# Second-norm gamma and beta moved from row-layout elementwise ops into the transposed evacuations, with the routed-row buffer written and recycled by the vector engine

A Trainium2 kernel in raw Bass, reviewed for correctness before it was run.

## The reference

~~~python
import numpy as np
import jax
import jax.numpy as jnp
def _softmax(x, axis=-1):
    return jax.nn.softmax(x, axis=axis)
def _gelu(x):
    return jax.nn.gelu(x, approximate=True)
def _silu(x):
    return jax.nn.silu(x)
def _sigmoid(x):
    return jax.nn.sigmoid(x)
def _layernorm(x, axis=-1, eps=1e-05):
    m = jnp.mean(x, axis=axis, keepdims=True)
    v = jnp.var(x, axis=axis, keepdims=True)
    return (x - m) / jnp.sqrt(v + eps)
def _scatter_add(tgt, idx, src, axis=0):
    return tgt.at[idx].add(src)
def _segment_sum(src, seg, n):
    return jax.ops.segment_sum(src, seg, n)
kernel_name = 'mk_seq_preln_d1_jaxref_r8_f1b352'
def setup_inputs(seed: int=0):
    np.random.seed(seed)
    _w = jnp.asarray
    def _L0_attn_setup():
        import jax, jax.numpy as jnp
        import numpy as np
        import math
        S = 128
        EPS = 1e-05
        def _rope_seq(x):
            B, L, two, s = x.shape
            half = s // 2
            pos = jnp.arange(L, dtype=jnp.float32)[:, None]
            inv_freq = 10000.0 ** (jnp.arange(half, dtype=jnp.float32) / half)
            sinusoid = pos[..., None] * inv_freq[None, None, :]
            sin = jnp.sin(sinusoid)
            cos = jnp.cos(sinusoid)
            x1, x2 = jnp.split(x, 2, axis=-1)
            return jnp.concatenate([x1 * cos - x2 * sin, x2 * cos + x1 * sin], axis=-1)
        key = jax.random.key(seed)
        ks = jax.random.split(key, 8)
        B, L, D = (8, 128, 128)
        E = 2 * D
        x = jax.random.normal(ks[0], (B, L, D), dtype=jnp.float32)
        g = jnp.ones((1,), dtype=jnp.float32)
        uv_w = jax.random.normal(ks[1], (2 * E + S, D), dtype=jnp.float32) * 0.02
        gamma = jax.random.uniform(ks[2], (2, S), dtype=jnp.float32)
        beta = jax.random.uniform(ks[3], (2, S), dtype=jnp.float32)
        w_rel = jax.random.uniform(ks[4], (2 * L - 1,), dtype=jnp.float32)
        o_w = jax.random.normal(ks[5], (D, E), dtype=jnp.float32) * 0.02
        res_scale = jnp.ones((D,), dtype=jnp.float32)
        return {'x': x, 'g': g, 'uv_w': uv_w, 'gamma': gamma, 'beta': beta, 'w_rel': w_rel, 'o_w': o_w, 'res_scale': res_scale}
    _L0_attn_in = _L0_attn_setup()
    def _L0_ffn_setup():
        import jax, jax.numpy as jnp
        import numpy as np
        B, S, H, F, E, K = (4, 512, 128, 512, 8, 2)
        LN_EPS = 1e-05
        key = jax.random.key(seed)
        kx, kr, k1, k2 = jax.random.split(key, 4)
        x = jax.random.normal(kx, (B, S, H), dtype=jnp.float32)
        gamma = jnp.ones((H,), jnp.float32)
        beta = jnp.zeros((H,), jnp.float32)
        Wr = jax.random.normal(kr, (H, E), jnp.float32) * 0.02
        br = jnp.zeros((E,), jnp.float32)
        W1 = jax.random.normal(k1, (E, H, F), jnp.float32) * (1.0 / np.sqrt(H))
        b1 = jnp.zeros((E, F), jnp.float32)
        W2 = jax.random.normal(k2, (E, F, H), jnp.float32) * (1.0 / np.sqrt(F))
        b2 = jnp.zeros((E, H), jnp.float32)
        return {'x': x, 'gamma': gamma, 'beta': beta, 'Wr': Wr, 'br': br, 'W1': W1, 'b1': b1, 'W2': W2, 'b2': b2}
    _L0_ffn_in = _L0_ffn_setup()
    _d = {'L0_attn_x': _L0_attn_in['x'], 'L0_attn_g': _L0_attn_in['g'], 'L0_attn_uv_w': _L0_attn_in['uv_w'], 'L0_attn_gamma': _L0_attn_in['gamma'], 'L0_attn_beta': _L0_attn_in['beta'], 'L0_attn_w_rel': _L0_attn_in['w_rel'], 'L0_attn_o_w': _L0_attn_in['o_w'], 'L0_attn_res_scale': _L0_attn_in['res_scale'], 'L0_ffn_gamma': _L0_ffn_in['gamma'], 'L0_ffn_beta': _L0_ffn_in['beta'], 'L0_ffn_Wr': _L0_ffn_in['Wr'], 'L0_ffn_br': _L0_ffn_in['br'], 'L0_ffn_W1': _L0_ffn_in['W1'], 'L0_ffn_b1': _L0_ffn_in['b1'], 'L0_ffn_W2': _L0_ffn_in['W2'], 'L0_ffn_b2': _L0_ffn_in['b2']}
    _x0 = _d['L0_attn_x']
    _d['L0_attn_x'] = jax.random.normal(jax.random.fold_in(jax.random.key(seed), 1), (8, 512, 128), dtype=_x0.dtype)
    del _x0
    return _d
def reference(L0_attn_x, L0_attn_g, L0_attn_uv_w, L0_attn_gamma, L0_attn_beta, L0_attn_w_rel, L0_attn_o_w, L0_attn_res_scale, L0_ffn_gamma, L0_ffn_beta, L0_ffn_Wr, L0_ffn_br, L0_ffn_W1, L0_ffn_b1, L0_ffn_W2, L0_ffn_b2):
    def _L0_attn_ref(x, g, uv_w, gamma, beta, w_rel, o_w, res_scale):
        import jax, jax.numpy as jnp
        import numpy as np
        import math
        S = 128
        EPS = 1e-05
        def _rope_seq(x):
            B, L, two, s = x.shape
            half = s // 2
            pos = jnp.arange(L, dtype=jnp.float32)[:, None]
            inv_freq = 10000.0 ** (jnp.arange(half, dtype=jnp.float32) / half)
            sinusoid = pos[..., None] * inv_freq[None, None, :]
            sin = jnp.sin(sinusoid)
            cos = jnp.cos(sinusoid)
            x1, x2 = jnp.split(x, 2, axis=-1)
            return jnp.concatenate([x1 * cos - x2 * sin, x2 * cos + x1 * sin], axis=-1)
        B, L, D = x.shape
        E = (uv_w.shape[0] - S) // 2
        sqrt_s = math.sqrt(S)
        norm = jnp.linalg.norm(x, axis=-1, keepdims=True) * D ** (-0.5)
        xn = x / jnp.maximum(norm, EPS) * g
        uv = jax.nn.silu(xn @ uv_w.T)
        u = uv[..., :E]
        v = uv[..., E:2 * E]
        base = uv[..., 2 * E:]
        base = base[:, :, None, :] * gamma[None, None] + beta
        base = _rope_seq(base)
        q = base[:, :, 0]
        k = base[:, :, 1]
        qk = jnp.einsum('bis,bjs->bij', q, k)
        idx = jnp.arange(L)[None, :] - jnp.arange(L)[:, None] + (L - 1)
        qk = qk + w_rel[idx][None]
        kernel = jnp.square(jax.nn.relu(qk / sqrt_s))
        out = u * jnp.einsum('bij,bje->bie', kernel, v)
        out = out @ o_w.T
        return x * res_scale + out
    def _L0_ffn_ref(x, gamma, beta, Wr, br, W1, b1, W2, b2):
        import jax, jax.numpy as jnp
        import numpy as np
        B, S, H, F, E, K = (4, 512, 128, 512, 8, 2)
        LN_EPS = 1e-05
        residual = x
        mu = jnp.mean(x, axis=-1, keepdims=True)
        var = jnp.var(x, axis=-1, keepdims=True)
        xn = (x - mu) * jax.lax.rsqrt(var + LN_EPS) * gamma + beta
        probs = jax.nn.softmax(xn @ Wr + br, axis=-1)
        scores, idx = jax.lax.top_k(probs, K)
        def expert_fn(w):
            W1_e, b1_e, W2_e, b2_e = w
            return jax.nn.relu(xn @ W1_e + b1_e) @ W2_e + b2_e
        full = jax.lax.map(expert_fn, (W1, b1, W2, b2))
        full = jnp.moveaxis(full, 0, 2)
        c = jnp.einsum('ef,efh->eh', jax.nn.relu(b1), W2) + b2
        c_total = c.sum(axis=0)
        sel_full = jnp.take_along_axis(full, idx[..., None], axis=2)
        c_sel = c[idx]
        output = jnp.sum(scores[..., None] * (sel_full - c_sel + c_total), axis=2)
        return residual + output
    x = L0_attn_x
    x = x + _L0_attn_ref(_layernorm(x, axis=-1), L0_attn_g, L0_attn_uv_w, L0_attn_gamma, L0_attn_beta, L0_attn_w_rel, L0_attn_o_w, L0_attn_res_scale)
    x = x + _L0_ffn_ref(_layernorm(x, axis=-1), L0_ffn_gamma, L0_ffn_beta, L0_ffn_Wr, L0_ffn_br, L0_ffn_W1, L0_ffn_b1, L0_ffn_W2, L0_ffn_b2)
    return x
_drawn_inputs = setup_inputs
def setup_inputs(seed=0):
    import zlib
    import numpy as np
    out = dict(_drawn_inputs(seed))
    spreads = {'L0_attn_res_scale': (1.0, 0.2),
     'L0_ffn_gamma': (1.0, 0.2),
     'L0_ffn_beta': (0.0, 0.1),
     'L0_ffn_br': (0.0, 0.1),
     'L0_ffn_b1': (0.0, 0.1),
     'L0_ffn_b2': (0.0, 0.1)}
    factors = {}
    for name, (base, spread) in spreads.items():
        noise = np.random.default_rng([zlib.crc32(name.encode()), seed]).standard_normal(out[name].shape)
        drawn = base * np.exp(spread * noise) if base else spread * noise
        out[name] = jnp.asarray(drawn.astype(out[name].dtype))
    for name, factor in factors.items():
        out[name] = (out[name] * factor).astype(out[name].dtype)
    return out
~~~

## The kernel before

This version passed the check below.

Parts that the change does not touch are left out, as marked.

~~~python
import concourse.bass as bass
from concourse import mybir
from contextlib import ExitStack
BATCH, L, D, S, E = 8, 512, 128, 128, 256
NE, F, TOPK = 8, 512, 2
P = 128
T = L // P
NT = BATCH * T
ROWS = BATCH * L
REGION = ROWS + P
SLOTS = NE * REGION + P
NSLOT = 8
NBLK = -(-(ROWS * TOPK // P + NE - 1) // NSLOT) * NSLOT
RW = D + 2
NOWHERE = ROWS * TOPK + 808
EPS = 1e-5
POOL0, ROPE, SOFT, TOP, POS = 16, 3, 8, 3, 8
TAIL_AT, TAB = 2, 16
HALF = S // 2
PARTS = ((0, 0), (0, 1), (1, 0))
FIN_DVE, FIN_POOL = (0, 1, 3, 5, 7), (2, 4, 6)
WROW = F + D + T
def build_layer(nc, x, g, uv_w, gamma, beta, w_rel, o_w, res_scale, ffn_gamma, ffn_beta,
                Wr, br, W1, b1, W2, b2, rope_cos, rope_sin, out):
    f32, f32r, u32, i32 = mybir.dt.float32, mybir.dt.float32r, mybir.dt.uint32, mybir.dt.int32
    ALU = mybir.AluOpType
    ACT = mybir.ActivationFunctionType
    AX = mybir.AxisListType.X
    slots = nc.dram_tensor("slots", [SLOTS, RW], f32).ap()
    y2 = nc.dram_tensor("y2", [ROWS * TOPK, D], f32).ap()
    w_long = nc.dram_tensor("w_long", [1, 2 * L - 1], f32).ap()
    NREL = w_rel.shape[1]
    ctx = ExitStack()
    with ctx:
        def sb(name, shape, dt=f32):
            return ctx.enter_context(nc.sbuf_tensor(name, shape, dt))
        def sem(name):
            return ctx.enter_context(nc.semaphore(name))
        def ps(name, shape):
            return ctx.enter_context(nc.psum_tensor(name, shape, f32))
        B_xT, B_m = ps("B_xT", [P, 512]), ps("B_m", [P, 512])
        B_uv, B_S, B_o = ps("B_uv", [P, 1024]), ps("B_S", [P, 2, 512]), ps("B_o", [P, 1024])
        B_T = (B_xT[:, 0:P], B_m[:, 0:P])
# ... lines 44 to 54 left out
        blk128 = sb("blk128", [P, NBLK])
        dest = sb("dest", [P, TOPK, T])
        zrow = sb("zrow", [P, RW])
        uvw_raw = sb("uvw_raw", [P, 5, D])
        ow_raw = sb("ow_raw", [P, E])
        uvT = sb("uvT", [P, 2, 5 * P], f32r)
        owT = sb("owT", [P, 2, D])
        G = sb("G", [P, 2, 7 * P], f32r)
        ident_r = sb("ident_r", [P, P], f32r)
        gb = sb("gb", [P, 2, 2])
        g_half = sb("g_half", [P, 2])
        g_col = sb("g_col", [P, 1])
        cosT = sb("cosT", [P, L])
        sinT = sb("sinT", [P, L])
        res_rep = sb("res_rep", [P, D])
        fg_rep = sb("fg_rep", [P, D])
        fb_rep = sb("fb_rep", [P, D])
        br_rep = sb("br_rep", [P, NE])
        wr_sb = sb("wr_sb", [P, NE])
        W1s = sb("W1s", [P, NE, WROW])
        W2s = sb("W2s", [P, NE * F])
        b2_rep = sb("b2_rep", [P, NE, D])
        b1_rows = sb("b1_rows", [NE * T, P])
        b1T = sb("b1T", [P, NE * T])
        c_sum = sb("c_sum", [P, D])
        d_b1 = W1s[:, :, F:]
# ... lines 81 to 109 left out
        K = sb("K", [P, T, L])
        go = sb("go", [P, 2, L])
        x1 = sb("x1", [P, T, D])
        st2 = sb("st2", [P, T, 6])
        mv2 = sb("mv2", [P, T, 2])
        pw2 = sb("pw2", [P, 2, T])
        rs2 = sb("rs2", [P, 2, T])
        sc2 = sb("sc2", [P, T])
        mr2 = sb("mr2", [P, T])
        xs2 = sb("xs2", [P, T, D])
        xg2 = sb("xg2", [P, T, D])
        rows = sb("rows", [P, 2, TOPK, T, RW])
        xnT = sb("xnT", [P, L])
        lg = sb("lg", [P, T, NE])
        mx = sb("mx", [P, T])
        lm = sb("lm", [P, T, NE])
        ex = sb("ex", [P, T, NE])
        sm = sb("sm", [P, T])
        ri = sb("ri", [P, T])
        pr = sb("pr", [P, T, NE])
        p8 = sb("p8", [P, T, 8])
        i8 = sb("i8", [P, T, 8], u32)
        idf = sb("idf", [P, TOPK, T])
        pick = sb("pick", [P, TOPK, T, NE])
        sel = sb("sel", [P, T, NE], f32r)
        ssum = sb("ssum", [P, NE])
# ... lines 136 to 138 left out
        pe = sb("pe", [P, T, NE])
        prod = sb("prod", [P, TOPK, T, NE])
        posf = sb("posf", [P, TOPK * T])
        pos = sb("pos", [P, 2, TOPK * T], u32)
        cnt = sb("cnt", [P, NE])
        cnt_i = sb("cnt_i", [P, NE], i32)
# ... lines 145 to 158 left out
        xb = sb("xb", [P, NSLOT, RW])
        xbT = sb("xbT", [P, 2, P])
        hT = K[:, 0:2, :]
        W1c = [b[:, :, :].rearrange("p k l -> p (k l)")[:, 0:WROW] for b in (t1, t2, qk, s_rel)]
        yd = sb("yd", [P, 2, D])
        yb = u2[:, 0, :].rearrange("p (n d) -> p n d", n=NSLOT)
        fin = [w[:, b * L * TOPK:(b + 1) * L * TOPK].rearrange("p (t k d) -> p t k d", t=T, k=TOPK)
               for w in (W1s[:, :, :].rearrange("p e w -> p (e w)"), W2s) for b in range(BATCH // 2)]
        s_dve0, s_act0 = sem("setup_dve_step"), sem("table_loaded")
        s_ld_uvw, s_ld_b1, s_ld_small, s_ld_skew = sem("uvw_loaded"), sem("b1_loaded"), sem("small_loaded"), sem("skew_loaded")
        s_w_row, s_ld_rope, s_ld_rep, s_ld_w = sem("bias_row_filled"), sem("rope_loaded"), sem("rep_loaded"), sem("experts_loaded")
        s_pool0 = sem("pool_constants")
        s_wT_ps, s_wT = sem("weights_transposed_psum"), sem("weights_transposed")
        s_gh = sem("g_half_ready")
        s_b1_ps, s_b1, s_c_ps, s_c = sem("b1T_ps"), sem("b1T_ready"), sem("c_ps"), sem("c_step")
        x_loaded = sem("x_loaded")
        ln1_step, ln1_var, ln1_rstd = sem("ln1_step"), sem("ln1_var"), sem("ln1_rstd")
        mr1_ready, rg_ready, xs_ready, z_ready, res_step = sem("mr1_ready"), sem("rg_ready"), sem("xs_ready"), sem("z_ready"), sem("res_step")
        xT_ps, xT_ready, xT_split = sem("xT_ps"), sem("xT_ready"), sem("xT_split")
        proj_ps, tanh_done, silu_done = sem("proj_ps"), sem("tanh_done"), sem("silu_done")
        scaled, rope_step = sem("base_scaled"), sem("rope_step")
        s_ps, k_step = sem("scores_ps"), sem("k_step")
        av_ps, gated, ow_ps, x1_ready = sem("av_ps"), sem("gated"), sem("ow_ps"), sem("x1_ready")
        ln2_step, ln2_var, ln2_rstd = sem("ln2_step"), sem("ln2_var"), sem("ln2_rstd")
        sc2_ready, xs2_ready, acc_ready = sem("sc2_ready"), sem("xs2_ready"), sem("acc_ready")
        xn_step, xn_copied = sem("xn_step"), sem("xn_copied")
        xnT_ps, xnT_ready, logit_ps = sem("xnT_ps"), sem("xnT_ready"), sem("logit_ps")
        soft_step, exp_done = sem("softmax_step"), sem("exp_done")
        top_step, prefix_ps, pos_step = sem("top_step"), sem("prefix_ps"), sem("pos_step")
        scattered = sem("scattered")
        cnt_ps, tab_step, tails = sem("count_ps"), sem("table_step"), sem("tails_zeroed")
        blk_loaded = [sem(f"blk_loaded{n}") for n in range(NSLOT)]
        blk_stored = [sem(f"blk_stored{n}") for n in range(NSLOT)]
        xbT_ps, xbT_ready = sem("xbT_ps"), sem("xbT_ready")
        h_ps, h_ready = sem("h_ps"), sem("h_ready")
        W1c_ready = sem("W1c_ready")
# ... lines 195 to 198 left out
        takes_wait = {e.engine: sem(f"takes_wait_{n}") for n, e in
                      enumerate((nc.vector, nc.gpsimd, nc.sync, nc.scalar))}
        block = ctx.enter_context(nc.Block())
        def after(eng, s, value):
            if not isinstance(value, int) or value > 0:
                eng.wait_ge(s, value)
        def tok(b):
            return bass.ds(b * T, T)
        def apart(eng):
            eng.sem_inc(takes_wait[eng.engine], 1)
        def pipeline(eng):
            def at(t):
                return [b if 0 <= b < BATCH else None for b in (t + 2, t + 1, t, t - 1)] + [t]
            for t in range(-2, BATCH + 1):
                yield at(t)
        def over_blocks(eng, first):
            for n in range(first, NBLK + 2):
                yield n, n
        def slot_count(n, m):
            return 16 * (m // NSLOT + 1) + 16 // NSLOT * (n - m)
        def add_choices(eng, batches, step):
            eng.wait_ge(acc_ready, BATCH)
            for count, b in enumerate(batches):
                eng.wait_ge(fin_loaded[b], 16)
                a = acc[:, b * T:(b + 1) * T, :]
                eng.tensor_tensor(a, a, fin[b][:, :, 0, :], ALU.add).then_inc(step, 1)
                eng.wait_ge(step, 2 * count + 1)
                eng.tensor_tensor(a, a, fin[b][:, :, 1, :], ALU.add).then_inc(step, 1)
        def rows_of(eng, b, q):
            eng.wait_ge(xs2_ready, b + 1)
            eng.tensor_tensor(xg2[:, :, :], xs2[:, :, :], fg_rep[:, :].unsqueeze(1).broadcast_to([P, T, D]),
                              ALU.mult).then_inc(xn_step, 1)
            eng.wait_ge(xn_step, 2 * b + 1)
            eng.tensor_tensor(rows[:, q % 2, 0, :, 0:D], xg2[:, :, :],
                              fb_rep[:, :].unsqueeze(1).broadcast_to([P, T, D]), ALU.add).then_inc(xn_step, 1)
        def zero_tails(eng, experts):
            for e in experts:
                row = eng.value_load(tail_pos[0:1, e:e + 1], min_val=0, max_val=SLOTS - 2 * P)
                eng.dma_start(slots[bass.ds(row, P), :], zrow[:, :]).then_inc(tails, 16)
        @block.sync
        def _(sp):
            def load_x(b):
                if b > 0:
                    sp.wait_ge(x_loaded, 16 * b)
# ... lines 243 to 246 left out
            sp.dma_start(b1_rows[:, :], b1.rearrange("e (c p) -> (e c) p", p=P)).then_inc(s_ld_b1, 16)
            load_x(1)
            sp.wait_ge(s_w_row, 1)
            sp.dma_start(w_long, w_row[:, :]).then_inc(s_ld_skew, 16)
            sp.dma_start(cosT[:, :], rope_cos).then_inc(s_ld_rope, 16)
            sp.dma_start(sinT[:, :], rope_sin).then_inc(s_ld_rope, 16)
            sp.wait_ge(s_ld_skew, 32)
            sp.dma_start(w_skew[:, :], bass.AP(tensor=w_long.tensor, offset=0,
                                               ap=[[1, P], [1, 7 * P]])).then_inc(s_ld_skew, 16)
            for rep, vector in ((res_rep, res_scale), (fg_rep, ffn_gamma), (fb_rep, ffn_beta), (br_rep, br)):
                sp.dma_start(rep[:, :], vector.partition_broadcast(P)).then_inc(s_ld_rep, 16)
            load_x(2)
            sp.dma_start(W1s[:, :, 0:F],
                         W1.rearrange("e h f -> h e f")).then_inc(s_ld_w, 16)
            sp.dma_start(W2s[:, :].rearrange("p (e c d) -> p e c d", e=NE, c=T),
                         W2.rearrange("e (c p) d -> p e c d", p=P)).then_inc(s_ld_w, 16)
            for b in range(3, BATCH):
                load_x(b)
            sp.dma_start(b2_rep[:, :, :].rearrange("p e d -> p (e d)"),
# ... lines 266 to 275 left out
            first_rows = [row_of(n) for n in range(NSLOT)]
            sp.wait_ge(scattered, 16 * TOPK * T * BATCH)
            sp.wait_ge(tails, 16 * (NE + 1))
            for n in range(NSLOT):
# ... lines 280 to 290 left out
            for b in range(BATCH):
                sp.dma_start(fin[b].rearrange("p t k d -> p t (k d)"), y2[b * L * TOPK:(b + 1) * L * TOPK, :].rearrange(
                    "(t p k) d -> p t (k d)", p=P, k=TOPK)).then_inc(fin_loaded[b], 16)
            for count, b in enumerate(FIN_POOL):
                sp.wait_ge(fin_pool_step, 2 * count + 2)
# ... lines 296 to 298 left out
        def _(pool):
# ... lines 300 to 328 left out
            def residual(b, q):
                pool.wait_ge(z_ready, b + 1)
                pool.tensor_tensor(z[:, q % 2], z[:, q % 2], res_rep[:, :].unsqueeze(1).broadcast_to([P, T, D]),
                                   ALU.mult).then_inc(res_step, 1)
                pool.wait_ge(res_step, 2 * b + 1)
                after(pool, x1_ready, b)
                pool.tensor_tensor(res[:, :, :], z[:, q % 2], x_all[:, tok(b), :], ALU.add).then_inc(res_step, 1)
            def ln2_pow(b):
                pool.wait_ge(ln2_var, b + 1)
                pool.tensor_tensor(rs2[:, :, :], pw2[:, :, :],
                                   minus_half[:, :].rearrange("p (a t) -> p a t", a=2),
                                   ALU.pow).then_inc(ln2_rstd, 1)
            def scatter(b, q):
                pool.wait_ge(pos_step, POS * (b + 1))
                pool.wait_ge(xn_copied, b + 1)
                apart(pool)
                for k in range(TOPK):
                    for t in range(T):
                        c = k * T + t
                        pool.indirect_dma_start(
                            out=slots, out_offset=bass.IndirectOffsetOnAxis(ap=pos[:, q % 2, c:c + 1], axis=0),
                            in_=rows[:, q % 2, k, t, :], in_offset=None).then_inc(scattered, 16)
            for n, p, a, r, q in pipeline(pool):
                if a is not None:
                    residual(a, q)
                if r is not None:
                    ln2_pow(r)
                if n is not None:
                    ln1_pow(n)
                if n is not None and p is None:
                    pool.wait_ge(s_ld_rep, 16 * 4)
                if r is not None and a is not None:
                    rows_of(pool, r, q + 1)
                if r is not None and not (isinstance(r, int) and r == 0):
                    scatter(r - 1, q)
                if r is not None and a is not None and not (isinstance(r, int) and r == 0):
                    pool.wait_ge(scattered, 16 * TOPK * T * r)
                    apart(pool)
            scatter(BATCH - 1, BATCH - 1)
            def put(n, k):
                pool.wait_ge(y_ready, n + 1)
                apart(pool)
                pool.indirect_dma_start(
                    out=y2, out_offset=bass.IndirectOffsetOnAxis(ap=xb[:, k, D:D + 1].bitcast(u32), axis=0),
                    in_=yb[:, k, :], in_offset=None, bounds_check=ROWS * TOPK - 1,
                    oob_is_err=False).then_inc(blk_stored[k], 16)
            for q in range(NBLK // NSLOT):
# ... lines 376 to 378 left out
        @block.scalar
        def _(act):
            act.dma_start(w_row[:, 0:NREL], w_rel).then_inc(s_ld_skew, 16)
            act.dma_start(ow_raw[:, :], o_w).then_inc(s_ld_uvw, 16)
            with nc.allow_non_contiguous_dma(reason="512 words, once"):
                for n, w in enumerate((gamma, beta)):
                    act.dma_start(gb[:, n, :], w.rearrange("k s -> s k")).then_inc(s_ld_small, 16)
                act.dma_start(g_col[:, :], g.partition_broadcast(P)).then_inc(s_ld_small, 16)
                act.dma_start(wr_sb[:, :], Wr).then_inc(s_ld_small, 16)
            act.wait_ge(s_pool0, POOL0)
            nc.scalar.activation(xnT[:, 0:1], ones[:, 0:1], ACT.Tanh).then_inc(s_act0, 1)
            def evac_xT(b, q):
                act.wait_ge(xT_ps, b + 1)
                after(act, proj_ps, 3 * b - 3)
                nc.scalar.activation(xT[:, q % 2, 0, :], B_xT[:, :], ACT.Copy).then_inc(xT_ready, 1)
            def tanh(b, n):
                th, ps = ((th_b, B_xT), (th_u, B_uv), (th_v, B_uv))[n]
                act.wait_ge(proj_ps, 3 * b + n + 1)
                after(act, silu_done, 3 * b + n - 2)
                nc.scalar.activation(th[:, :], ps[:, :], ACT.Tanh, scale=0.5).then_inc(tanh_done, 1)
            def evac_xnT(b):
                act.wait_ge(xnT_ps, b + 1)
                after(act, logit_ps, b)
                nc.scalar.activation(xnT[:, :], B_m[:, :], ACT.Copy).then_inc(xnT_ready, 1)
            def exps(b):
                act.wait_ge(soft_step, SOFT * b + 3)
                nc.scalar.activation(ex[:, :, :], lm[:, :, :], ACT.Exp).then_inc(exp_done, 1)
            def tile_affine(outs, ins, scale, bias):
                for t in range(T):
                    last = nc.scalar.activation(outs(t), ins(t), ACT.Identity, bias=bias[:, t:t + 1],
                                                scale=scale[:, t:t + 1])
                return last
            def scaled_x(b):
                act.wait_ge(rg_ready, 2 * b + 2)
                after(act, xT_ps, b)
                apart(act)
                tile_affine(lambda t: xs[:, t, :], lambda t: x_all[:, bass.ds(b * T + t, 1), :].rearrange("p a d -> p (a d)"),
                            rg, mrg).then_inc(xs_ready, 1)
            def first_norm(b, q):
                act.wait_ge(mr1_ready, b + 1)
                after(act, res_step, 2 * b - 2)
                apart(act)
                tile_affine(lambda t: z[:, q % 2, t, :], lambda t: x_all[:, bass.ds(b * T + t, 1), :].rearrange("p a d -> p (a d)"),
                            rs1[:, 0, :], mr1).then_inc(z_ready, 1)
# ... lines 423 to 430 left out
            def scale_base(b):
# ... lines 432 to 434 left out
                for k in range(2):
                    nc.scalar.activation(gbase[:, k, :], base2[:, :], ACT.Identity, bias=gb[:, 1, k:k + 1],
                                         scale=g_half[:, k:k + 1]).then_inc(scaled, 1)
            def swap_base(b, lo, hi):
                act.wait_ge(scaled, 4 * b + 2)
                nc.scalar.activation(gswap[lo:lo + HALF, :, :], gbase[hi:hi + HALF, :, :], ACT.Copy).then_inc(scaled, 1)
            def residual_of_ffn(b):
                act.wait_ge(sc2_ready, b + 1)
                tile_affine(lambda t: acc[:, bass.ds(b * T + t, 1), :].rearrange("p a d -> p (a d)"),
                            lambda t: x1[:, t, :], sc2, mr2).then_inc(acc_ready, 1)
            def copy_rows(b, q):
                act.wait_ge(xn_step, 2 * b + 2)
                nc.scalar.activation(rows[:, q % 2, 1, :, 0:D], rows[:, q % 2, 0, :, 0:D], ACT.Copy).then_inc(xn_copied, 1)
            for n, p, a, r, q in pipeline(act):
                if p is not None:
                    tanh(p, 0)
                if a is not None:
                    squares(a, 0)
                    squares(a, 1)
                if p is not None:
                    scale_base(p)
                if a is not None:
                    squares(a, 2)
                    squares(a, 3)
                if p is not None and a is None:
                    act.wait_ge(s_ld_skew, 32)
                if p is not None:
# ... lines 462 to 482 left out
            for n, m in over_blocks(act, -2):
                if m + 2 < NBLK:
                    e = act.value_load(d_tab[0:1, bass.ds(n + 2, 1)], min_val=0, max_val=(NE - 1) * WROW)
                    after(act, yd_ready, n - 1)
                    nc.scalar.activation(W1c[(m + 2) % 4], W1s[:, :, :].rearrange("p e w -> p (e w)")[:, bass.ds(e, WROW)],
                                         ACT.Copy).then_inc(W1c_ready, 1)
                if 0 <= m - 2 < NBLK:
                    act.wait_ge(yd_ready, n - 1)
                    nc.scalar.activation(yb[:, (m - 2) % NSLOT, :], yd[:, m % 2, :], ACT.Copy,
                                         scale=xb[:, (m - 2) % NSLOT, D + 1:D + 2]).then_inc(y_ready, 1)
                if m + 2 < NBLK:
                    act.wait_ge(xbT_ps, n + 3)
                    after(act, h_ps, n + 1)
                    nc.scalar.activation(xbT[:, m % 2, :], B_T[m % 2], ACT.Copy).then_inc(xbT_ready, 1)
            for count, b in enumerate(FIN_DVE):
                act.wait_ge(fin_step, 2 * count + 2)
                act.dma_start(out[b, :, :].rearrange("(t p) d -> p t d", p=P), acc[:, b * T:(b + 1) * T, :]).then_inc(stored, 16)
            act.wait_ge(stored, 16 * len(FIN_DVE))
        @block.tensor
        def _(te):
            te.wait_ge(s_pool0, POOL0)
            te.wait_ge(s_ld_uvw, 32)
            for c in range(4):
# ... lines 506 to 510 left out
            te.wait_ge(s_ld_b1, 16)
            nc.tensor.transpose(B_m[:, 0:NE * T], b1_rows[:, :], ident[0:NE * T, 0:NE * T]).then_inc(s_b1_ps, 1)
            te.wait_ge(s_wT, 2)
            def bias_window():
# ... lines 515 to 579 left out
            def output(b):
                te.wait_ge(gated, b + 1)
                for t in range(T):
                    for c in range(2):
                        last = nc.tensor.matmul(B_o[:, t * P:(t + 1) * P], go[:, c, t * P:(t + 1) * P], owT[:, c, :],
                                                start=(c == 0), stop=(c == 1))
                last.then_inc(ow_ps, 1)
            def transpose_xn(b, q):
                after(te, pos_step, POS * (b - 1) + 1)
                te.wait_ge(xn_step, 2 * b + 2)
                for t in range(T):
                    last = nc.tensor.transpose(B_m[:, t * P:(t + 1) * P], rows[:, q % 2, 0, t, 0:D], ident[:, :])
                last.then_inc(xnT_ps, 1)
            def router(b):
                te.wait_ge(xnT_ready, b + 1)
                for t in range(T):
                    last = nc.tensor.matmul(B_m[:, t * NE:(t + 1) * NE], xnT[:, t * P:(t + 1) * P], wr_sb[:, :],
                                            start=True, stop=True)
                last.then_inc(logit_ps, 1)
            def prefix(b):
                te.wait_ge(top_step, TOP * (b + 1))
                nc.tensor.matmul(B_m[:, 0:T * NE], before_r[:, :], sel[:, :, :], start=True, stop=False)
                for t in range(T - 1):
                    nc.tensor.matmul(B_m[:, (t + 1) * NE:T * NE], ones_r[:, :],
                                     sel[:, t, :].unsqueeze(1).broadcast_to([P, T - 1 - t, NE]),
                                     start=False, stop=False, skip_group_check=True)
                last = nc.tensor.matmul(B_m[:, 0:T * NE], ones_r[:, :], selcum[:, :].unsqueeze(1).broadcast_to([P, T, NE]),
                                        start=False, stop=True)
                last.then_inc(prefix_ps, 1)
            for n, p, a, r, q in pipeline(te):
                if isinstance(a, int) and a == 0:
                    te.wait_ge(s_wT, 4)
                if a is not None:
                    scores(a)
                if r is not None and a is not None and not (isinstance(r, int) and r == 0):
                    prefix(r - 1)
                if p is not None:
# ... lines 617 to 643 left out
            te.wait_ge(pos_step, POS * BATCH)
            nc.tensor.matmul(B_m[:, 0:NE], ones_r[:, :], selcum[:, :], start=True, stop=True).then_inc(cnt_ps, 1)
            te.wait_ge(s_c, 4)
            te.wait_ge(tab_step, TAB)
            for n, m in over_blocks(te, -2):
                if 0 <= m < NBLK:
                    te.wait_ge(W1c_ready, n + 1)
                    te.wait_ge(xbT_ready, n + 1)
                    after(te, h_ready, n - 1)
                    for c in range(T):
# ... lines 654 to 658 left out
                if m + 2 < NBLK:
                    te.wait_ge(blk_loaded[(m + 2) % NSLOT], slot_count(n + 2, m + 2))
                    after(te, xbT_ready, n + 1)
                    nc.tensor.transpose(B_T[m % 2], xb[:, (m + 2) % NSLOT, 0:D], ident[:, :]).then_inc(xbT_ps, 1)
                if 0 <= m - 1 < NBLK:
                    te.wait_ge(h_ready, n)
# ... lines 665 to 670 left out
        def _(dve):
# ... lines 672 to 684 left out
            cp(before_r[:, :], before[:, :])
            ts(selcum[:, :], ones[:, 0:NE], 0.0, None, ALU.mult).then_inc(s_dve0, 1)
            dve.wait_ge(s_ld_skew, 16)
            cp(w_row[:, NREL:], w_row[:, NREL - 1:NREL].broadcast_to([1, 2 * L - 1 - NREL])).then_inc(s_w_row, 1)
            def small_weights():
                dve.wait_ge(s_ld_small, 16 * 4)
                ts(g_half[:, :], gb[:, 0, :], 0.5, None, ALU.mult).then_inc(s_gh, 1)
            def weights():
                dve.wait_ge(s_wT_ps, 1)
# ... lines 694 to 698 left out
                cp(d_b1[:, :, D:D + T], B_m[:, 0:NE * T].rearrange("p (e c) -> p e c", e=NE))
                ts(b1T[:, :], B_m[:, 0:NE * T], 0.0, None, ALU.max).then_inc(s_b1, 1)
            def bias_window():
                dve.wait_ge(s_wT_ps, 2)
                cp(ident_r[:, :], ident[:, :])
                cp(G[:, 0, :], B_o[:, 0:7 * P]).then_inc(s_wT, 1)
                dve.wait_ge(s_wT, 3)
                tt(G[:, 1, :], B_o[:, 0:7 * P], G[:, 0, :].bitcast(f32), ALU.subtract).then_inc(s_wT, 1)
            def expert_constants():
                dve.wait_ge(s_c_ps, 1)
# ... lines 709 to 730 left out
            def ln1_apply(b):
                dve.wait_ge(ln1_rstd, b + 1)
                after(dve, z_ready, b)
                stt(mr1[:, :], mv1[:, :, 0], -1.0, rs1[:, 0, :], ALU.mult, ALU.mult).then_inc(mr1_ready, 1)
                after(dve, xs_ready, b)
                ts(rg[:, :], rs1[:, 1, :], g_col[:, :], None, ALU.mult).then_inc(rg_ready, 1)
                dve.wait_ge(rg_ready, 2 * b + 1)
                stt(mrg[:, :], mv1[:, :, 0], -1.0, rg[:, :], ALU.mult, ALU.mult).then_inc(rg_ready, 1)
            def xT_rest(b, q):
                dve.wait_ge(xT_ready, b + 1)
                tt(xT[:, q % 2, 1, :], B_xT[:, :], xT[:, q % 2, 0, :].bitcast(f32), ALU.subtract).then_inc(xT_split, 1)
            def silu(b, n, q):
                dve.wait_ge(tanh_done, 3 * b + n + 1)
# ... lines 744 to 749 left out
                o, th, ps = ((base2[:, :], th_b, B_xT), (u2[:, q % 2, :], th_u, B_uv),
                             (v2[:, q % 2, :, :].rearrange("p t e -> p (t e)"), th_v, B_uv))[n]
                stt(o, th[:, :], 1.0, ps[:, :], ALU.add, ALU.mult).then_inc(silu_done, 1)
            both = [P, 2, L]
            def rope_cos(b):
# ... lines 755 to 757 left out
                tt(t1[:, :, :], gbase[:, :, :], cosT[:, :].unsqueeze(1).broadcast_to(both),
                   ALU.mult).then_inc(rope_step, 1)
            def rope_sin(b):
                after(dve, rope_step, ROPE * b)
                dve.wait_ge(scaled, 4 * b + 4)
                tt(t2[:, :, :], gswap[:, :, :], sinT[:, :].unsqueeze(1).broadcast_to(both),
                   ALU.mult).then_inc(rope_step, 1)
            def rope_sum(b):
                dve.wait_ge(rope_step, ROPE * b + 2)
                after(dve, s_ps, 4 * b)
                tt(qk[:, :, :], t1[:, :, :], t2[:, :, :], ALU.add).then_inc(rope_step, 1)
            def gate(b, q):
                dve.wait_ge(av_ps, b + 1)
                after(dve, ow_ps, b)
                tt(go[:, :, :], B_o[:, :].rearrange("p (c l) -> p c l", c=2),
                   u2[:, q % 2, :].rearrange("p (c l) -> p c l", c=2), ALU.mult).then_inc(gated, 1)
            def ln2_stats(b):
                link = chain(ln2_step, 2, b)
                dve.wait_ge(ow_ps, b + 1)
                dve.wait_ge(res_step, 2 * b + 2)
                after(dve, acc_ready, b)
                stt(x1[:, :, :], B_o[:, 0:T * D].rearrange("p (t d) -> p t d", t=T), 1.0 / (4 * S), res[:, :, :],
                    ALU.mult, ALU.add).then_inc(x1_ready, 1)
                dve.wait_ge(x1_ready, b + 1)
                for t in range(T):
                    last = nc.vector.bn_stats(st2[:, t, :], x1[:, t, :])
                link(last)
                apart(dve)
                for t in range(T):
                    last = nc.vector.bn_aggr(mv2[:, t, :], st2[:, t, :])
                link(last)
                ts(pw2[:, 0, :], mv2[:, :, 1], EPS, None, ALU.add)
                ts(pw2[:, 1, :], mv2[:, :, 1], 1.0 + EPS, EPS * EPS, ALU.mult, ALU.add).then_inc(ln2_var, 1)
            def ln2_apply(b):
                dve.wait_ge(ln2_rstd, b + 1)
                ts(sc2[:, :], rs2[:, 0, :], 1.0, None, ALU.add)
                stt(mr2[:, :], mv2[:, :, 0], -1.0, rs2[:, 0, :], ALU.mult, ALU.mult).then_inc(sc2_ready, 1)
                after(dve, xn_step, 2 * b)
                for t in range(T):
                    last = ts(xs2[:, t, :], x1[:, t, :], mv2[:, t, 0:1], rs2[:, 1, t:t + 1], ALU.subtract, ALU.mult)
                last.then_inc(xs2_ready, 1)
            def logits(b):
                link = chain(soft_step, SOFT, b)
                dve.wait_ge(logit_ps, b + 1)
                tne = [P, T, NE]
                link(tt(lg[:, :, :], B_m[:, 0:T * NE].rearrange("p (t e) -> p t e", t=T),
                        br_rep[:, :].unsqueeze(1).broadcast_to(tne), ALU.add))
                link(red(mx[:, :], lg[:, :, :], AX, ALU.max))
                link(tt(lm[:, :, :], lg[:, :, :], mx[:, :].unsqueeze(2).broadcast_to(tne), ALU.subtract), wait=False)
                return link
            def softmax(b, link):
                tne = [P, T, NE]
                dve.wait_ge(exp_done, b + 1)
                link(red(sm[:, :], ex[:, :, :], AX, ALU.add))
                link(nc.vector.reciprocal(ri[:, :], sm[:, :]))
                link(tt(pr[:, :, :], ex[:, :, :], ri[:, :].unsqueeze(2).broadcast_to(tne), ALU.mult), wait=False)
            def largest(b, link):
                dve.wait_ge(soft_step, SOFT * b + 6)
                apart(dve)
                for t in range(T):
                    last = nc.vector.max(p8[:, t, :], pr[:, t, :])
                link(last)
                apart(dve)
                for t in range(T):
                    last = nc.vector.max_index(i8[:, t, :], p8[:, t, :], pr[:, t, :])
                link(last)
            def top(b):
# ... lines 825 to 830 left out
            def positions(b, q):
                link = chain(pos_step, POS, b)
                dve.wait_ge(prefix_ps, b + 1)
                link(tt(pe[:, :, :], B_m[:, 0:T * NE].rearrange("p (t e) -> p t e", t=T),
                        region8[:, :].unsqueeze(1).broadcast_to([P, T, NE]), ALU.add))
                link(red(ssum[:, :], sel[:, :, :].bitcast(f32).rearrange("p t e -> p e t"), AX, ALU.add), wait=False)
                link(tt(prod[:, :, :, :], pick[:, :, :, :], pe[:, :, :].unsqueeze(1).broadcast_to([P, TOPK, T, NE]),
                        ALU.mult))
                link(red(posf[:, :], prod[:, :, :, :].rearrange("p k t e -> p (k t) e"), AX, ALU.add))
                link(tt(selcum[:, :], selcum[:, :].bitcast(f32), ssum[:, :], ALU.add))
                link(cp(pos[:, q % 2, :], posf[:, :]), wait=False)
                cp(rows[:, q % 2, :, :, D:D + 1].bitcast(u32).rearrange("p k t a -> p k (t a)"), dest[:, :, :])
                link(cp(rows[:, q % 2, :, :, D + 1:D + 2].rearrange("p k t a -> p k (t a)"),
                        p8[:, :, 0:TOPK].rearrange("p t k -> p k t")))
                link(ts(dest[:, :, :], dest[:, :, :], float(L * TOPK), None, ALU.add))
            dve.wait_ge(s_dve0, 1)
            dve.wait_ge(s_pool0, POOL0)
            for n, p, a, r, q in pipeline(dve):
                if p is not None:
                    silu(p, 0, q + 1)
                if n is not None:
                    ln1_stats(n)
                if n is not None and p is None:
                    small_weights()
                if r is not None:
                    ln2_apply(r)
                if r is not None and a is None:
                    rows_of(dve, r, q + 1)
                if r is not None and a is not None and not (isinstance(r, int) and r == 0):
                    positions(r - 1, q)
                if p is not None:
                    rope_cos(p)
                if p is not None and a is None:
                    silu(p, 1, q + 1)
                if n is not None:
                    ln1_apply(n)
                if n is not None and p is None:
                    weights()
                if p is not None and a is not None:
                    silu(p, 1, q + 1)
                if p is not None:
                    rope_sin(p)
                if p is not None and a is None:
                    bias_window()
                if isinstance(r, int) and r == 0:
                    dve.wait_ge(s_ld_rep, 16 * 4)
                if p is not None:
                    rope_sum(p)
                if r is not None:
                    link = logits(r)
                if n is not None:
                    xT_rest(n, q)
                if r is not None:
                    softmax(r, link)
                if a is not None:
# ... lines 886 to 891 left out
                if a is not None:
                    ln2_stats(a)
                if a is not None and p is None:
                    positions(r, q + 1)
            positions(BATCH - 1, BATCH - 1)
# ... lines 897 to 934 left out
_INS = ["L0_attn_x", "L0_attn_g", "L0_attn_uv_w", "L0_attn_gamma", "L0_attn_beta", "L0_attn_w_rel",
# ... lines 936 to 943 left out
def kernel(**inputs):
# ... lines 945 to 951 left out
    args = [nc.dram_tensor(name, a.shape, mybir.dt.from_np(a.dtype), kind="ExternalInput").ap()
            for name, a in arrays.items()]
    out = nc.dram_tensor("out", (BATCH, L, D), mybir.dt.float32, kind="ExternalOutput").ap()
# ... lines 955 to 958 left out
~~~

## The change

The FFN scale and shift were applied on rows by two elementwise passes through `xs2` and `xg2`, on Pool for all batches but the last, whose passes ran on VectorE. After a transpose the feature index lies on partitions, so the same affine can ride as per-partition `scale=fg_col` and `bias=fb_col` on the PSUM evacuations ScalarE already performs. The rows scattered to `slots` then hold only normalised values. VectorE writes them straight into `rows`, dropping two staging buffers, two elementwise passes per batch and a Pool stall on the scatter.

~~~diff
--- before.py
+++ after.py
@@ -66,10 +66,10 @@
         g_col = sb("g_col", [P, 1])
         cosT = sb("cosT", [P, L])
         sinT = sb("sinT", [P, L])
         res_rep = sb("res_rep", [P, D])
-        fg_rep = sb("fg_rep", [P, D])
-        fb_rep = sb("fb_rep", [P, D])
+        fg_col = sb("fg_col", [P, 1])
+        fb_col = sb("fb_col", [P, 1])
         br_rep = sb("br_rep", [P, NE])
         wr_sb = sb("wr_sb", [P, NE])
         W1s = sb("W1s", [P, NE, WROW])
         W2s = sb("W2s", [P, NE * F])
@@ -115,10 +115,8 @@
         pw2 = sb("pw2", [P, 2, T])
         rs2 = sb("rs2", [P, 2, T])
         sc2 = sb("sc2", [P, T])
         mr2 = sb("mr2", [P, T])
-        xs2 = sb("xs2", [P, T, D])
-        xg2 = sb("xg2", [P, T, D])
         rows = sb("rows", [P, 2, TOPK, T, RW])
         xnT = sb("xnT", [P, L])
         lg = sb("lg", [P, T, NE])
         mx = sb("mx", [P, T])
@@ -166,8 +164,9 @@
                for w in (W1s[:, :, :].rearrange("p e w -> p (e w)"), W2s) for b in range(BATCH // 2)]
         s_dve0, s_act0 = sem("setup_dve_step"), sem("table_loaded")
         s_ld_uvw, s_ld_b1, s_ld_small, s_ld_skew = sem("uvw_loaded"), sem("b1_loaded"), sem("small_loaded"), sem("skew_loaded")
         s_w_row, s_ld_rope, s_ld_rep, s_ld_w = sem("bias_row_filled"), sem("rope_loaded"), sem("rep_loaded"), sem("experts_loaded")
+        s_ld_affine = sem("ffn_affine_loaded")
         s_pool0 = sem("pool_constants")
         s_wT_ps, s_wT = sem("weights_transposed_psum"), sem("weights_transposed")
         s_gh = sem("g_half_ready")
         s_b1_ps, s_b1, s_c_ps, s_c = sem("b1T_ps"), sem("b1T_ready"), sem("c_ps"), sem("c_step")
@@ -180,9 +179,9 @@
         s_ps, k_step = sem("scores_ps"), sem("k_step")
         av_ps, gated, ow_ps, x1_ready = sem("av_ps"), sem("gated"), sem("ow_ps"), sem("x1_ready")
         ln2_step, ln2_var, ln2_rstd = sem("ln2_step"), sem("ln2_var"), sem("ln2_rstd")
         sc2_ready, xs2_ready, acc_ready = sem("sc2_ready"), sem("xs2_ready"), sem("acc_ready")
-        xn_step, xn_copied = sem("xn_step"), sem("xn_copied")
+        xn_copied = sem("xn_copied")
         xnT_ps, xnT_ready, logit_ps = sem("xnT_ps"), sem("xnT_ready"), sem("logit_ps")
         soft_step, exp_done = sem("softmax_step"), sem("exp_done")
         top_step, prefix_ps, pos_step = sem("top_step"), sem("prefix_ps"), sem("pos_step")
         scattered = sem("scattered")
@@ -223,15 +222,8 @@
                 a = acc[:, b * T:(b + 1) * T, :]
                 eng.tensor_tensor(a, a, fin[b][:, :, 0, :], ALU.add).then_inc(step, 1)
                 eng.wait_ge(step, 2 * count + 1)
                 eng.tensor_tensor(a, a, fin[b][:, :, 1, :], ALU.add).then_inc(step, 1)
-        def rows_of(eng, b, q):
-            eng.wait_ge(xs2_ready, b + 1)
-            eng.tensor_tensor(xg2[:, :, :], xs2[:, :, :], fg_rep[:, :].unsqueeze(1).broadcast_to([P, T, D]),
-                              ALU.mult).then_inc(xn_step, 1)
-            eng.wait_ge(xn_step, 2 * b + 1)
-            eng.tensor_tensor(rows[:, q % 2, 0, :, 0:D], xg2[:, :, :],
-                              fb_rep[:, :].unsqueeze(1).broadcast_to([P, T, D]), ALU.add).then_inc(xn_step, 1)
         def zero_tails(eng, experts):
             for e in experts:
                 row = eng.value_load(tail_pos[0:1, e:e + 1], min_val=0, max_val=SLOTS - 2 * P)
                 eng.dma_start(slots[bass.ds(row, P), :], zrow[:, :]).then_inc(tails, 16)
@@ -252,9 +244,9 @@
             sp.dma_start(sinT[:, :], rope_sin).then_inc(s_ld_rope, 16)
             sp.wait_ge(s_ld_skew, 32)
             sp.dma_start(w_skew[:, :], bass.AP(tensor=w_long.tensor, offset=0,
                                                ap=[[1, P], [1, 7 * P]])).then_inc(s_ld_skew, 16)
-            for rep, vector in ((res_rep, res_scale), (fg_rep, ffn_gamma), (fb_rep, ffn_beta), (br_rep, br)):
+            for rep, vector in ((res_rep, res_scale), (br_rep, br)):
                 sp.dma_start(rep[:, :], vector.partition_broadcast(P)).then_inc(s_ld_rep, 16)
             load_x(2)
             sp.dma_start(W1s[:, :, 0:F],
                          W1.rearrange("e h f -> h e f")).then_inc(s_ld_w, 16)
@@ -355,16 +347,11 @@
                     ln2_pow(r)
                 if n is not None:
                     ln1_pow(n)
                 if n is not None and p is None:
-                    pool.wait_ge(s_ld_rep, 16 * 4)
-                if r is not None and a is not None:
-                    rows_of(pool, r, q + 1)
+                    pool.wait_ge(s_ld_rep, 16 * 2)
                 if r is not None and not (isinstance(r, int) and r == 0):
                     scatter(r - 1, q)
-                if r is not None and a is not None and not (isinstance(r, int) and r == 0):
-                    pool.wait_ge(scattered, 16 * TOPK * T * r)
-                    apart(pool)
             scatter(BATCH - 1, BATCH - 1)
             def put(n, k):
                 pool.wait_ge(y_ready, n + 1)
                 apart(pool)
@@ -384,8 +371,10 @@
                 for n, w in enumerate((gamma, beta)):
                     act.dma_start(gb[:, n, :], w.rearrange("k s -> s k")).then_inc(s_ld_small, 16)
                 act.dma_start(g_col[:, :], g.partition_broadcast(P)).then_inc(s_ld_small, 16)
                 act.dma_start(wr_sb[:, :], Wr).then_inc(s_ld_small, 16)
+                act.dma_start(fg_col[:, :], ffn_gamma.rearrange("(d a) -> d a", a=1)).then_inc(s_ld_affine, 16)
+                act.dma_start(fb_col[:, :], ffn_beta.rearrange("(d a) -> d a", a=1)).then_inc(s_ld_affine, 16)
             act.wait_ge(s_pool0, POOL0)
             nc.scalar.activation(xnT[:, 0:1], ones[:, 0:1], ACT.Tanh).then_inc(s_act0, 1)
             def evac_xT(b, q):
                 act.wait_ge(xT_ps, b + 1)
@@ -398,9 +387,11 @@
                 nc.scalar.activation(th[:, :], ps[:, :], ACT.Tanh, scale=0.5).then_inc(tanh_done, 1)
             def evac_xnT(b):
                 act.wait_ge(xnT_ps, b + 1)
                 after(act, logit_ps, b)
-                nc.scalar.activation(xnT[:, :], B_m[:, :], ACT.Copy).then_inc(xnT_ready, 1)
+                after(act, s_ld_affine, 0 if b else 32)
+                nc.scalar.activation(xnT[:, :], B_m[:, :], ACT.Identity, bias=fb_col[:, :],
+                                     scale=fg_col[:, :]).then_inc(xnT_ready, 1)
             def exps(b):
                 act.wait_ge(soft_step, SOFT * b + 3)
                 nc.scalar.activation(ex[:, :, :], lm[:, :, :], ACT.Exp).then_inc(exp_done, 1)
             def tile_affine(outs, ins, scale, bias):
@@ -442,9 +433,9 @@
                 act.wait_ge(sc2_ready, b + 1)
                 tile_affine(lambda t: acc[:, bass.ds(b * T + t, 1), :].rearrange("p a d -> p (a d)"),
                             lambda t: x1[:, t, :], sc2, mr2).then_inc(acc_ready, 1)
             def copy_rows(b, q):
-                act.wait_ge(xn_step, 2 * b + 2)
+                act.wait_ge(xs2_ready, b + 1)
                 nc.scalar.activation(rows[:, q % 2, 1, :, 0:D], rows[:, q % 2, 0, :, 0:D], ACT.Copy).then_inc(xn_copied, 1)
             for n, p, a, r, q in pipeline(act):
                 if p is not None:
                     tanh(p, 0)
@@ -492,9 +483,10 @@
                                          scale=xb[:, (m - 2) % NSLOT, D + 1:D + 2]).then_inc(y_ready, 1)
                 if m + 2 < NBLK:
                     act.wait_ge(xbT_ps, n + 3)
                     after(act, h_ps, n + 1)
-                    nc.scalar.activation(xbT[:, m % 2, :], B_T[m % 2], ACT.Copy).then_inc(xbT_ready, 1)
+                    nc.scalar.activation(xbT[:, m % 2, :], B_T[m % 2], ACT.Identity, bias=fb_col[:, :],
+                                         scale=fg_col[:, :]).then_inc(xbT_ready, 1)
             for count, b in enumerate(FIN_DVE):
                 act.wait_ge(fin_step, 2 * count + 2)
                 act.dma_start(out[b, :, :].rearrange("(t p) d -> p t d", p=P), acc[:, b * T:(b + 1) * T, :]).then_inc(stored, 16)
             act.wait_ge(stored, 16 * len(FIN_DVE))
@@ -585,9 +577,9 @@
                                                 start=(c == 0), stop=(c == 1))
                 last.then_inc(ow_ps, 1)
             def transpose_xn(b, q):
                 after(te, pos_step, POS * (b - 1) + 1)
-                te.wait_ge(xn_step, 2 * b + 2)
+                te.wait_ge(xs2_ready, b + 1)
                 for t in range(T):
                     last = nc.tensor.transpose(B_m[:, t * P:(t + 1) * P], rows[:, q % 2, 0, t, 0:D], ident[:, :])
                 last.then_inc(xnT_ps, 1)
             def router(b):
@@ -787,15 +779,16 @@
                     last = nc.vector.bn_aggr(mv2[:, t, :], st2[:, t, :])
                 link(last)
                 ts(pw2[:, 0, :], mv2[:, :, 1], EPS, None, ALU.add)
                 ts(pw2[:, 1, :], mv2[:, :, 1], 1.0 + EPS, EPS * EPS, ALU.mult, ALU.add).then_inc(ln2_var, 1)
-            def ln2_apply(b):
+            def ln2_apply(b, q):
                 dve.wait_ge(ln2_rstd, b + 1)
                 ts(sc2[:, :], rs2[:, 0, :], 1.0, None, ALU.add)
                 stt(mr2[:, :], mv2[:, :, 0], -1.0, rs2[:, 0, :], ALU.mult, ALU.mult).then_inc(sc2_ready, 1)
-                after(dve, xn_step, 2 * b)
-                for t in range(T):
-                    last = ts(xs2[:, t, :], x1[:, t, :], mv2[:, t, 0:1], rs2[:, 1, t:t + 1], ALU.subtract, ALU.mult)
+                after(dve, scattered, 16 * TOPK * T * (b - 1))
+                for t in range(T):
+                    last = ts(rows[:, q % 2, 0, t, 0:D], x1[:, t, :], mv2[:, t, 0:1], rs2[:, 1, t:t + 1],
+                              ALU.subtract, ALU.mult)
                 last.then_inc(xs2_ready, 1)
             def logits(b):
                 link = chain(soft_step, SOFT, b)
                 dve.wait_ge(logit_ps, b + 1)
@@ -852,11 +845,9 @@
                     ln1_stats(n)
                 if n is not None and p is None:
                     small_weights()
                 if r is not None:
-                    ln2_apply(r)
-                if r is not None and a is None:
-                    rows_of(dve, r, q + 1)
+                    ln2_apply(r, q + 1)
                 if r is not None and a is not None and not (isinstance(r, int) and r == 0):
                     positions(r - 1, q)
                 if p is not None:
                     rope_cos(p)
@@ -872,9 +863,9 @@
                     rope_sin(p)
                 if p is not None and a is None:
                     bias_window()
                 if isinstance(r, int) and r == 0:
-                    dve.wait_ge(s_ld_rep, 16 * 4)
+                    dve.wait_ge(s_ld_rep, 16 * 2)
                 if p is not None:
                     rope_sum(p)
                 if r is not None:
                     link = logits(r)
~~~

## The check

The check is the build for the chip, then a run in the instruction-level simulator with its race detector on. The run must end, and the outputs must be finite and agree with the reference within bounds. The ways it can end:

A. it passes
B. a data race: two accesses to the same memory (SBUF, PSUM or DRAM) that nothing orders, a PSUM bank conflict among them
C. a semaphore race: a wait that different increments can meet, or an increment or clear that is not ordered with a wait and can change what the wait sees
D. deadlock or hang: instructions wait on each other for ever, whether the build finds the cycle, the simulator stops, or the run times out
E. NaN or inf turns up in an output or on the way
F. wrong values: finite, but they differ from the reference by more than the check allows
G. a read of memory that was never written or still holds another tile's data, or an access out of bounds
H. the build refuses the kernel: no space, an operand or instruction that the hardware rules do not allow, or a check of the builder such as low-precision accumulation
I. the chip stops the program with an error

## The review, before the run

**Numerics and layout.** Safe. `xnT` and `xbT` hold feature d on partition d, so `Identity(scale*x + bias)` with `[P, 1]` columns equals the old row-wise gamma and beta. The router and the experts both read the evacuated copy, so both receive the affine once. Zero tail rows now become beta rather than 0. They stay finite, and their results are still meant to be dropped by `bounds_check`.

**Loads.** Two DMAs raise `s_ld_affine`, and ACT waits for 32 at b = 0. Later uses, including the block loop, follow on the same engine. `s_ld_rep` now has two DMAs, and both visible waits were lowered to `16 * 2`.

**Parity.** r = t-1 and q = t, so `ln2_apply(r, q + 1)` uses `rows[:, r % 2]`. That matches `transpose_xn`, `copy_rows`, `positions` and `scatter`.

**Readers of new rows.** `transpose_xn` and `copy_rows` wait `xs2_ready >= b+1`, which the last `ts` of the batch raises. `scatter` waits on `pos_step` and `xn_copied`, both later than that write. Safe.

**PSUM.** The order on `B_m` (transpose, evacuate, router, logits, prefix, positions) keeps its waits. Safe.

**Deadlock.** `ln2_apply(b)` waits for scatter(b-2), which depends only on work from trip t = b or earlier. No cycle.

**Reuse of `rows` and `pos`.** This rests on `after(dve, scattered, 16 * TOPK * T * (b - 1))`. One batch is 8 DMAs of 16, or 128. The wait must mean that batches 0 to b-2 have landed, so nothing from batch b-1 may be able to add to the count yet.

- For b = 2 to 6, DVE runs `ln2_apply(b)` and then `positions(b-1)` in the same trip. Pool's scatter(b-1) needs `pos_step >= POS*b`, so it follows the wait. At most 128*(b-1) can be present, and the wait is exact.
- For b = 7 the order differs. At t = 7 (a = 7, p None, r = 6) the tail `if a is not None and p is None: positions(r, q + 1)` runs `positions(6)` before `ln2_apply(7)` at t = 8.
- Scatter(6) needs `pos_step >= 56` and `xn_copied >= 7`, and both are reached by work from t = 7. Pool's t = 8 trip is only `ln2_pow(7)` and then `scatter(6)`.
- So scatter(6) can be in flight while DVE waits for `scattered >= 768`. Up to 128 increments from batch 6 can stand in for missing ones from batch 5, which reads the `rows[:, 1]` and `pos[:, 1]` about to be rewritten.

The old code prevented this with `pool.wait_ge(scattered, 16 * TOPK * T * r)`. At t = 7 that held Pool until 768, before `ln2_pow(7)` and scatter(6). It also gave DVE its order through `ln2_rstd`. The change deletes that wait, and nothing else observes scatter(5) before scatter(6) is issued.

Sharing the Pool queue does not repair this. The Trainium skill's page "DMA: Bandwidth & Descriptors" says DMAs through one engine or queue may finish their writes out of order. It also warns that with two DMAs in flight on one semaphore, the later one can fill the earlier one's count. The kernel respects this elsewhere: `load_x` waits for `16 * b` before the next load, block slots have one semaphore each, and SP waits for the full `scattered` total.

In simulated time scatter(5) has probably finished by then, so values would likely agree. The ordering check should still object, because increments of `scattered` are unordered with an intermediate wait on it. A data race on `rows` is the same fault seen from the memory side.

**Least trusted place:** the `scattered` wait in `ln2_apply` for batch 7.

Chances: A 0.13, B 0.09, C 0.70, D 0.02, E 0.01, F 0.02, G 0.01, H 0.02, I 0.00.

Forecast: C

## The result

The version failed with a semaphore race.

~~~text
SemaphoreRace: DVE (I-9214) waits for semaphore $157 scattered >= 768, which can be met by Pool (I-1670) (incremented it to 656), Pool (I-1673) (incremented it to 672), Pool (I-1676) (incremented it to 688), Pool (I-1679) (incremented it to 704), Pool (I-1682) (incremented it to 720), Pool (I-1685) (incremented it to 736), Pool (I-1688) (incremented it to 752), Pool (I-1691) (incremented it to 768) and also by Pool (I-1676) (incremented it to 688), Pool (I-1679) (incremented it to 704), Pool (I-1682) (incremented it to 720), Pool (I-1685) (incremented it to 736), Pool (I-1688) (incremented it to 752), Pool (I-1691) (incremented it to 768), Pool (I-1699) (incremented it to 784), Pool (I-1702) (incremented it to 800): on hardware the wait may pass after either.
~~~

## The repair

A later version passed the same check. Against the failing version:

~~~diff
--- before.py
+++ after.py
@@ -178,19 +178,19 @@
         scaled, rope_step = sem("base_scaled"), sem("rope_step")
         s_ps, k_step = sem("scores_ps"), sem("k_step")
         av_ps, gated, ow_ps, x1_ready = sem("av_ps"), sem("gated"), sem("ow_ps"), sem("x1_ready")
         ln2_step, ln2_var, ln2_rstd = sem("ln2_step"), sem("ln2_var"), sem("ln2_rstd")
         sc2_ready, xs2_ready, acc_ready = sem("sc2_ready"), sem("xs2_ready"), sem("acc_ready")
         xn_copied = sem("xn_copied")
         xnT_ps, xnT_ready, logit_ps = sem("xnT_ps"), sem("xnT_ready"), sem("logit_ps")
         soft_step, exp_done = sem("softmax_step"), sem("exp_done")
         top_step, prefix_ps, pos_step = sem("top_step"), sem("prefix_ps"), sem("pos_step")
-        scattered = sem("scattered")
+        scattered = (sem("scattered_even"), sem("scattered_odd"))
         cnt_ps, tab_step, tails = sem("count_ps"), sem("table_step"), sem("tails_zeroed")
         blk_loaded = [sem(f"blk_loaded{n}") for n in range(NSLOT)]
         blk_stored = [sem(f"blk_stored{n}") for n in range(NSLOT)]
         xbT_ps, xbT_ready = sem("xbT_ps"), sem("xbT_ready")
         h_ps, h_ready = sem("h_ps"), sem("h_ready")
         W1c_ready = sem("W1c_ready")
         y_ps, yd_ready, y_ready = sem("y_ps"), sem("yd_ready"), sem("y_ready")
         fin_loaded = [sem(f"fin_loaded{b}") for b in range(BATCH)]
         fin_step, fin_pool_step = sem("fin_step"), sem("fin_pool_step")
@@ -260,19 +260,20 @@
             sp.dma_start(slots[NE * REGION:SLOTS, :], zrow[:, :]).then_inc(tails, 16)
             sp.wait_ge(tab_step, TAIL_AT)
             zero_tails(sp, range(0, NE // 2))
             def row_of(n):
                 return sp.value_load(row_tab[0:1, bass.ds(n, 1)], min_val=0, max_val=SLOTS - P)
             def load_block(row, k):
                 sp.dma_start(xb[:, k, :], slots[bass.ds(row, P), :]).then_inc(blk_loaded[k], 16)
             sp.wait_ge(tab_step, TAB)
             first_rows = [row_of(n) for n in range(NSLOT)]
-            sp.wait_ge(scattered, 16 * TOPK * T * BATCH)
+            sp.wait_ge(scattered[0], 16 * TOPK * T * (BATCH // 2))
+            sp.wait_ge(scattered[1], 16 * TOPK * T * (BATCH // 2))
             sp.wait_ge(tails, 16 * (NE + 1))
             for n in range(NSLOT):
                 load_block(first_rows[n], n)
             for q in range(1, NBLK // NSLOT):
                 for k in range(NSLOT):
                     n = q * NSLOT + k
                     sp.wait_ge(y_ready, n - NSLOT + 1)
                     apart(sp)
                     sp.wait_ge(blk_stored[k], q * 16)
@@ -333,19 +334,19 @@
             def scatter(b, q):
                 pool.wait_ge(pos_step, POS * (b + 1))
                 pool.wait_ge(xn_copied, b + 1)
                 apart(pool)
                 for k in range(TOPK):
                     for t in range(T):
                         c = k * T + t
                         pool.indirect_dma_start(
                             out=slots, out_offset=bass.IndirectOffsetOnAxis(ap=pos[:, q % 2, c:c + 1], axis=0),
-                            in_=rows[:, q % 2, k, t, :], in_offset=None).then_inc(scattered, 16)
+                            in_=rows[:, q % 2, k, t, :], in_offset=None).then_inc(scattered[b % 2], 16)
             for n, p, a, r, q in pipeline(pool):
                 if a is not None:
                     residual(a, q)
                 if r is not None:
                     ln2_pow(r)
                 if n is not None:
                     ln1_pow(n)
                 if n is not None and p is None:
                     pool.wait_ge(s_ld_rep, 16 * 2)
@@ -778,19 +779,19 @@
                 for t in range(T):
                     last = nc.vector.bn_aggr(mv2[:, t, :], st2[:, t, :])
                 link(last)
                 ts(pw2[:, 0, :], mv2[:, :, 1], EPS, None, ALU.add)
                 ts(pw2[:, 1, :], mv2[:, :, 1], 1.0 + EPS, EPS * EPS, ALU.mult, ALU.add).then_inc(ln2_var, 1)
             def ln2_apply(b, q):
                 dve.wait_ge(ln2_rstd, b + 1)
                 ts(sc2[:, :], rs2[:, 0, :], 1.0, None, ALU.add)
                 stt(mr2[:, :], mv2[:, :, 0], -1.0, rs2[:, 0, :], ALU.mult, ALU.mult).then_inc(sc2_ready, 1)
-                after(dve, scattered, 16 * TOPK * T * (b - 1))
+                after(dve, scattered[b % 2], 16 * TOPK * T * (b // 2))
                 for t in range(T):
                     last = ts(rows[:, q % 2, 0, t, 0:D], x1[:, t, :], mv2[:, t, 0:1], rs2[:, 1, t:t + 1],
                               ALU.subtract, ALU.mult)
                 last.then_inc(xs2_ready, 1)
             def logits(b):
                 link = chain(soft_step, SOFT, b)
                 dve.wait_ge(logit_ps, b + 1)
                 tne = [P, T, NE]
                 link(tt(lg[:, :, :], B_m[:, 0:T * NE].rearrange("p (t e) -> p t e", t=T),
~~~

## Why

**The fault.** Three places make it together.

- The new recycling wait in `ln2_apply`: `after(dve, scattered, 16 * TOPK * T * (b - 1))`.
- The deleted wait on Pool: `pool.wait_ge(scattered, 16 * TOPK * T * r)`.
- The tail of the DVE loop, unchanged: `if a is not None and p is None:` followed by `positions(r, q + 1)`.

Each batch scatters TOPK * T = 8 DMAs of 16, or 128. The wait for batch b therefore asks for batches 0 to b-2. A count on one shared semaphore can mean that only if batch b-1 cannot add to it before those batches have landed.

For b = 2 to 6 this holds. `ln2_apply(b)` precedes `positions(b-1)` in the same DVE trip. Pool's `scatter(b-1)` needs `pos_step >= POS * b`, so it comes after the wait.

Batch 7 differs.

- In trip t = 7, a = 7, r = 6 and p is None, so the tail runs `positions(6)`.
- `ln2_apply(7)` comes only in trip t = 8, and its wait is for 128 * 6 = 768.
- Pool's trip t = 8 runs `ln2_pow(7)` and then `scatter(6)`, with no wait on `scattered` between `scatter(5)` and `scatter(6)`.

So batch 6 may add to the count while DVE is waiting for batch 5.

**The message.** Counting in 16s, 656 to 768 are DMAs 41 to 48, which is batch 5. 784 and 800 are DMAs 49 and 50, the first two of batch 6. The second list in the message omits the increments to 656 and 672 and adds those to 784 and 800. Two batch 6 completions can stand in for two batch 5 ones, and the wait can then pass while batch 5 still reads `rows[:, 1]`.

Before the change, Pool at t = 7 issued `scatter(5)` and then waited for 16 * 8 * 6 = 768. That came before `ln2_pow(7)` and `scatter(6)`, when 768 was also the largest possible count. DVE inherited the order through `ln2_rstd`.

**The repair.** Two lines remove the fault: `.then_inc(scattered[b % 2], 16)` and `after(dve, scattered[b % 2], 16 * TOPK * T * (b // 2))`.

- For b = 7 the wait is now on the odd semaphore, for 128 * 3 = 384: batches 1, 3 and 5.
- The next odd increments are batch 7's. `scatter(7)` waits for `xn_copied`, whose `copy_rows(7)` waits for `xs2_ready`, which follows this very wait.
- The even batches, 6 included, no longer touch that count.

The same argument makes every other b exact, since b // 2 is the number of earlier batches of that parity. This is a cure rather than a silencing: the wait now names exactly the scatters that read the half about to be rewritten.

The tuple of two semaphores and the two SP waits of 128 * 4 = 512 are bookkeeping for the split. The old SP wait for the full total was unambiguous. The repair leaves the `fg_col`/`bias` evacuations, `s_ld_affine`, the lowered `s_ld_rep` counts and the `rows` layout alone, so they have no part in the fault.

Restoring a Pool wait for batches 0 to 5 before `scatter(6)` should also order the increments, at the price of the stall. Not run on this version.

**Not settled.** The message does not say why only two of batch 6's eight increments are listed. It reports one wait. That the failing version's waits for b = 2 to 6 are sound is argued here from the code; the repaired version replaced them.

## On a chip

It could do harm on a chip: the Trainium skill's page "DMA: Bandwidth & Descriptors" warns that two in-flight DMAs on one semaphore can satisfy a count before the earlier has landed, and records stale data from it. Here DVE could overwrite `rows[:, 1]` with batch 7 while batch 5's scatter still reads it, putting wrong rows in `slots`. No chip run is shown, and the window may be narrow because batch 5 is issued one Pool trip before batch 6.

## The review in hindsight

The forecast was C and the cause matched. The deciding step was not to accept the general formula after b = 2 to 6 checked out, but to trace the drain of the pipeline: "For b = 7 the order differs." It placed `positions(6)` in trip t = 7 ahead of `ln2_apply(7)` at t = 8, and worked out that `scatter(6)` can be in flight during a wait for 768. The message names that very value and the increments to 784 and 800.

Asking what the deleted Pool wait had done, and finding that DVE had depended on it through `ln2_rstd`, completed the argument.

The choice between C and B was also reasoned rightly: the review saw that a race on `rows` would be the memory side of the same fault and still put the semaphore first. The case for a semaphore race did not rest on its remark that batch 5 "has probably finished by then" in simulated time.

## What to carry to other kernels

When a change deletes a wait on a DMA semaphore, or moves it to another engine, list which later DMAs may already add to that semaphore at the new place. A count identifies particular transfers only if no later increment can arrive before those transfers have landed. Check the fill and drain trips of a software pipeline separately, because the order of stages may differ there. With a double-buffered source, one semaphore per buffer half can make the count exact: check that the wait asks for the full total issued so far from that half, and that the next transfer from it is issued only after the wait.
